# Edge-gated graph layer with pre-layernorm, mean aggregation and residual output projection

A Trainium2 kernel in raw Bass, and a series of changes to it. Each change is traced through the code, then its result is given.

The vector, scalar and sync engines first normalise the node rows into `h_dram`. From the sorted destinations the vector and sync engines also derive the lowest node and the node span of each of the 403 blocks of 1024 edges. For every block the tensor engine then runs two small matmuls with Gelu after each on the scalar engine, followed by a folded last matmul that gives the edge scores, while GpSimd gathers source rows into an eight-slot ring. The vector engine multiplies scores by rows, and one-hot matmuls reduce the messages into a 64-column window that is added into `acc`; the branch `wide` loops over several windows when a block spans more nodes. A final pass projects `acc`, divides by the counts and adds the residual. All order between engines comes from explicit semaphores, with one semaphore per ring slot for the DMAs.

## The reference

~~~python
import numpy as np
import jax
import jax.numpy as jnp
def _softmax(x, axis=-1):
    return jax.nn.softmax(x, axis=axis)
def _gelu(x):
    return jax.nn.gelu(x, approximate=True)
def _silu(x):
    return jax.nn.silu(x)
def _sigmoid(x):
    return jax.nn.sigmoid(x)
def _layernorm(x, axis=-1, eps=1e-05):
    m = jnp.mean(x, axis=axis, keepdims=True)
    v = jnp.var(x, axis=axis, keepdims=True)
    return (x - m) / jnp.sqrt(v + eps)
def _scatter_add(tgt, idx, src, axis=0):
    return tgt.at[idx].add(src)
def _segment_sum(src, seg, n):
    return jax.ops.segment_sum(src, seg, n)
kernel_name = 'mk_gnn_preln_d1_gnn_r8_15a96f'
def setup_inputs(seed: int=0):
    np.random.seed(seed)
    _w = jnp.asarray
    def _rec_inputs():
        import jax
        import jax.numpy as jnp
        _gk = jax.random.key(seed)
        x = -0.0005121 + 1.001 * jax.random.normal(jax.random.fold_in(_gk, 1), (12500, 64), jnp.float32)
        _s = jax.random.randint(jax.random.fold_in(_gk, 2), (200000,), 0, 12500, jnp.int32)
        _d = jax.random.randint(jax.random.fold_in(_gk, 3), (200000,), 0, 12500, jnp.int32)
        _loop = jnp.arange(12500, dtype=jnp.int32)
        src = jnp.concatenate([_s, _d, _loop])
        dst = jnp.concatenate([_d, _s, _loop])
        _o = jnp.argsort(dst, stable=True)
        src = src[_o]
        dst = dst[_o]
        edge_attr_32 = -5.3897e-05 + 0.999841 * jax.random.normal(jax.random.fold_in(_gk, 11), (412500, 32), jnp.float32)
        return (x, src, dst, edge_attr_32)
    x, src, dst, edge_attr_32 = _rec_inputs()
    def _L0_gnn_setup():
        import jax, jax.numpy as jnp
        import numpy as np
        N = 6250
        E = 100000
        IN_DIM = 64
        OUT_DIM = 64
        PE_DIM = 32
        HID = 64
        gelu = lambda t: jax.nn.gelu(t, approximate=False)
        key = jax.random.key(seed)
        ks = jax.random.split(key, 12)
        def lin(k, fan_in, fan_out):
            bound = 1.0 / np.sqrt(fan_in)
            kw, kb = jax.random.split(k)
            W = jax.random.uniform(kw, (fan_in, fan_out), jnp.float32, -bound, bound)
            b = jax.random.uniform(kb, (fan_out,), jnp.float32, -bound, bound)
            return (W, b)
        x = jax.random.normal(ks[0], (N, IN_DIM), jnp.float32)
        pe_val = jax.random.normal(ks[1], (E, PE_DIM), jnp.float32)
        pe_index = jax.random.randint(ks[2], (2, E), 0, N, jnp.int64 if jax.config.jax_enable_x64 else jnp.int32)
        W0, b0 = lin(ks[3], PE_DIM, HID)
        W1, b1 = lin(ks[4], HID, HID)
        W2, b2 = lin(ks[5], HID, HID)
        W3, b3 = lin(ks[6], HID, IN_DIM)
        Wo, bo = lin(ks[7], IN_DIM, OUT_DIM)
        return {'x': x, 'pe_val': pe_val, 'pe_index': pe_index, 'W0': W0, 'b0': b0, 'W1': W1, 'b1': b1, 'W2': W2, 'b2': b2, 'W3': W3, 'b3': b3, 'Wo': Wo, 'bo': bo}
    _L0_gnn_all = _L0_gnn_setup()
    _L0_gnn_in = {k: v for k, v in _L0_gnn_all.items() if k in ('W0', 'b0', 'W1', 'b1', 'W2', 'b2', 'W3', 'b3', 'Wo', 'bo')}
    del _L0_gnn_all
    return {'x': x, 'src': src, 'dst': dst, 'edge_attr_32': edge_attr_32, 'L0_gnn_W0': _L0_gnn_in['W0'], 'L0_gnn_b0': _L0_gnn_in['b0'], 'L0_gnn_W1': _L0_gnn_in['W1'], 'L0_gnn_b1': _L0_gnn_in['b1'], 'L0_gnn_W2': _L0_gnn_in['W2'], 'L0_gnn_b2': _L0_gnn_in['b2'], 'L0_gnn_W3': _L0_gnn_in['W3'], 'L0_gnn_b3': _L0_gnn_in['b3'], 'L0_gnn_Wo': _L0_gnn_in['Wo'], 'L0_gnn_bo': _L0_gnn_in['bo']}
def reference(x, src, dst, edge_attr_32, L0_gnn_W0, L0_gnn_b0, L0_gnn_W1, L0_gnn_b1, L0_gnn_W2, L0_gnn_b2, L0_gnn_W3, L0_gnn_b3, L0_gnn_Wo, L0_gnn_bo):
    import jax
    import jax.numpy as jnp
    def _L0_gnn_ref(x, pe_val, pe_index, W0, b0, W1, b1, W2, b2, W3, b3, Wo, bo):
        import jax, jax.numpy as jnp
        import numpy as np
        N = 6250
        E = 100000
        IN_DIM = 64
        OUT_DIM = 64
        PE_DIM = 32
        HID = 64
        gelu = lambda t: jax.nn.gelu(t, approximate=False)
        h0 = pe_val @ W0 + b0
        h = gelu(h0) @ W1 + b1
        h = gelu(h) @ W2 + b2
        h0 = h0 + h
        score = h0 @ W3 + b3
        src, dst = (pe_index[0], pe_index[1])
        msg = x[src] * score
        n = x.shape[0]
        sums = jax.ops.segment_sum(msg, dst, num_segments=n)
        cnt = jax.ops.segment_sum(jnp.ones((msg.shape[0], 1), msg.dtype), dst, num_segments=n)
        wV = sums / jnp.maximum(cnt, 1.0)
        return wV @ Wo + bo
    edge_index = jnp.stack([src, dst])
    h = jnp.maximum(_layernorm(x, axis=-1), 0.0)
    x = x + _L0_gnn_ref(h, edge_attr_32, edge_index, L0_gnn_W0, L0_gnn_b0, L0_gnn_W1, L0_gnn_b1, L0_gnn_W2, L0_gnn_b2, L0_gnn_W3, L0_gnn_b3, L0_gnn_Wo, L0_gnn_bo)
    return x
_drawn_inputs = setup_inputs
def setup_inputs(seed=0):
    import zlib
    import numpy as np
    out = dict(_drawn_inputs(seed))
    spreads = {}
    factors = {'L0_gnn_b0': 4.477,
     'L0_gnn_W1': 8.0,
     'L0_gnn_b1': 8.0,
     'L0_gnn_W2': 8.0,
     'L0_gnn_b2': 4.844,
     'L0_gnn_b3': 3.051}
    for name, (base, spread) in spreads.items():
        noise = np.random.default_rng([zlib.crc32(name.encode()), seed]).standard_normal(out[name].shape)
        drawn = base * np.exp(spread * noise) if base else spread * noise
        out[name] = jnp.asarray(drawn.astype(out[name].dtype))
    for name, factor in factors.items():
        out[name] = (out[name] * factor).astype(out[name].dtype)
    return out
~~~

## The kernel

This version passes the check below.

~~~python
from contextlib import ExitStack
import concourse.bass as bass
from concourse import mybir
F32 = mybir.dt.float32
I32 = mybir.dt.int32
ALU = mybir.AluOpType
ACT = mybir.ActivationFunctionType
AX_X = mybir.AxisListType.X
P = 128
N = 12500
D = 64
DE = 32
E = 412500
TILES = 8
HALF = TILES // 2 * P
BLOCK = TILES * P
NB = -(-E // BLOCK)
LAST_TILES = TILES // 2 + -(-(E - (NB - 1) * BLOCK - HALF) // P) if E > (NB - 1) * BLOCK + HALF else TILES
WIN = 64
DC = D + 1
NP = 125
NC = N // NP
EPS = 1e-5
G_RING = 8
IN_RING = 4
RAW = 4
LN_ROWS = 25
CHUNKS = -(-NB // P)
C_W1 = 0
C_W0 = C_W1 + P
C_FOLD = C_W0 + P
C_W3 = C_FOLD + D + DE + 1
C_B0 = C_W3 + D
C_B1 = C_B0 + 1
C_WO = C_B1 + 1
C_E = C_WO + DC
C_B3 = C_E + D + DE + 1
C_BO = C_B3 + D
C_ALL = C_BO + D
def edge_gated_layer(nc, x, edges, src, dst, dst_rows, weights, out):
    with ExitStack() as ctx:
        def sb(name, shape, dt=F32):
            return ctx.enter_context(nc.sbuf_tensor(name, shape, dt))
        def psum(name):
            return ctx.enter_context(nc.psum_tensor(name, [P, 512], F32))
        def sem(name):
            return ctx.enter_context(nc.semaphore(name))
        h_dram = nc.dram_tensor("h_rows", [N, D], F32, kind="Internal").ap()
        bounds_dram = nc.dram_tensor("block_bounds", [2, CHUNKS * P], I32, kind="Internal").ap()
        wp = sb("wp", [P, C_ALL])
        w_last = sb("w_last", [D + DE + 1, D])
        w1 = wp[:, C_W1:C_W1 + P]
        w0 = wp[0:2 * DE, C_W0:C_W0 + P]
        b0 = wp[:, C_B0:C_B0 + 1]
        b1 = wp[:, C_B1:C_B1 + 1]
        wo = wp[0:DC, C_WO:C_WO + DC]
        bo = wp[0:NP, C_BO:C_BO + D]
        xs = sb("xs", [NP, NC, D])
        acc = sb("acc", [DC, N + WIN])
        ln_d = sb("ln_d", [P, 4, LN_ROWS, D])
        ln_sq = sb("ln_sq", [P, 2, LN_ROWS, D])
        ln_sum = sb("ln_sum", [P, 4, LN_ROWS])
        ln_var = sb("ln_var", [P, 4, LN_ROWS])
        ln_std = sb("ln_std", [P, 4, LN_ROWS])
        dst_i = sb("dst_i", [P, NB, TILES], I32)
        dst_rel = dst_i[:, :, :].bitcast(F32)
        rows_i = sb("rows_i", [P, 2, BLOCK], I32)
        bounds = sb("bounds", [P, 2, CHUNKS], I32)
        base_b = sb("base_b", [P, NB], I32)
        top = sb("top", [1, NB], I32)
        span = sb("span", [1, NB], I32)
        widest = sb("widest", [1, 1], I32)
        iota_i = sb("iota_i", [P, WIN], I32)
        iota = sb("iota", [P, WIN])
        idx = sb("idx", [P, G_RING, TILES], I32)
        pair = sb("pair", [2 * DE, IN_RING, HALF])
        act_in = sb("act_in", [D + DE + 1, IN_RING, 2, HALF])
        g1 = sb("g1", [P, 2, HALF])
        rows = sb("rows", [P, G_RING, TILES, D])
        hot = sb("hot", [P, 2, TILES, WIN])
        msg = sb("msg", [P, 2, TILES, DC])
        shifted = sb("shifted", [P, TILES])
        ps_h0 = [psum("ps_h0a"), psum("ps_h0b")]
        ps_h1 = [psum("ps_h1a"), psum("ps_h1b")]
        ps_s = [psum("ps_sa"), psum("ps_sb")]
        ps_w = [psum("ps_wa"), psum("ps_wb")]
        x_in = [sem(f"x_in{c}") for c in range(4)]
        weights_in = sem("weights_in")
        rows_in = [sem(f"rows_in{c}") for c in range(2)]
        bounds_out = sem("bounds_out")
        base_in = sem("base_in")
        dst_in = sem("dst_in")
        h_out = sem("h_out")
        y_out = sem("y_out")
        set_up = sem("set_up")
        ln_step = sem("ln_step")
        ln_centred = sem("ln_centred")
        ln_squared = sem("ln_squared")
        ln_var_ready = sem("ln_var_ready")
        ln_std_ready = sem("ln_std_ready")
        h_ready = sem("h_ready")
        raw_ready = sem("raw_ready")
        fold_done = sem("fold_done")
        w_last_ready = sem("w_last_ready")
        bounds_step = sem("bounds_step")
        bounds_ready = sem("bounds_ready")
        plan_ready = sem("plan_ready")
        pair_in = [sem(f"pair_in{s}") for s in range(IN_RING)]
        attr_in = [sem(f"attr_in{s}") for s in range(IN_RING)]
        idx_in = [sem(f"idx_in{s}") for s in range(G_RING)]
        gathered = [sem(f"gathered{s}") for s in range(G_RING)]
        h0_done = sem("h0_done")
        g1_done = sem("g1_done")
        h1_done = sem("h1_done")
        g2_done = sem("g2_done")
        score_done = sem("score_done")
        gathers_begun = sem("gathers_begun")
        added = sem("added")
        msg_done = sem("msg_done")
        sums_done = sem("sums_done")
        acc_done = sem("acc_done")
        win_hot = sem("win_hot")
        win_shift = sem("win_shift")
        windows_ended = sem("windows_ended")
        win_sums = sem("win_sums")
        x_biased = sem("x_biased")
        proj_done = sem("proj_done")
        cnt_ready = sem("cnt_ready")
        y_mul = sem("y_mul")
        y_ready = sem("y_ready")
        x_nodes = x.rearrange("(p c) d -> p c d", p=NP)
        h_nodes = h_dram.rearrange("(p c) d -> p c d", p=NP)
        y_nodes = out.rearrange("(p c) d -> p c d", p=NP)
        LN_STEPS = NC // LN_ROWS
        jobs = [(LN_ROWS, NP)] * LN_STEPS + [(RAW * TILES // 2, P)] * 2
        ln_y = ln_d[0:NP, :, :, :].rearrange("p k n d -> p (k n) d")
        PER = 512 // DC
        groups = [(c, min(PER, NC - c)) for c in range(0, NC, PER)]
        banks = [ps_h0[0], ps_h1[0], ps_h0[1], ps_h1[1]]
        def blocks_loop(eng, first, end, unroll, step):
            turns = (end - first) // unroll
            with eng.Fori(0, turns) as i:
                for u in range(unroll):
                    step(i * unroll + (first + u), first + u)
            for b in range(first + turns * unroll, end):
                step(b, b)
        def uses(b, ring):
            return (b >> ring.bit_length() - 1) + 1
        def tiles_of(b):
            return LAST_TILES if isinstance(b, int) and b == NB - 1 else TILES
        block = ctx.enter_context(nc.Block())
        @block.sync
        def _(sp):
            def load_idx(b, s):
                sp.dma_start(idx[:, s % G_RING, :], src[one(b), :, :].rearrange("o p t -> p (o t)")
                             ).then_inc(idx_in[s % G_RING], 16)
            def load_pair(b, s):
                sp.dma_start(pair[:, s % IN_RING, :],
                             edges[one(b), :, :, :].rearrange("o g f j -> (o g f) j")
                             ).then_inc(pair_in[s % IN_RING], 16)
            def load_attr(b, s):
                sp.dma_start(act_in[D:D + DE, s % IN_RING, :, :],
                             edges[one(b), :, :, :].rearrange("o g f j -> f (o g) j")
                             ).then_inc(attr_in[s % IN_RING], 16)
            for b in range(G_RING):
                load_idx(b, b)
            for c in range(LN_STEPS):
                cols = slice(c * LN_ROWS, (c + 1) * LN_ROWS)
                sp.dma_start(xs[:, cols, :], x_nodes[:, cols, :]).then_inc(x_in[c], 16)
            sp.dma_start(wp[:, :], weights).then_inc(weights_in, 16)
            for b in range(2):
                load_pair(b, b)
                load_attr(b, b)
            sp.dma_start(dst_i[:, :, :], dst).then_inc(dst_in, 16)
            for c in range(CHUNKS):
                n = len(range(c, NB, CHUNKS))
                if c >= 2:
                    sp.wait_ge(bounds_step, 1 + 2 * (c - 1))
                sp.dma_start(rows_i[0:n, c % 2, :], dst_rows[c:NB:CHUNKS, :]
                             ).then_inc(rows_in[c % 2], 16)
            for b in range(2, IN_RING):
                load_pair(b, b)
                load_attr(b, b)
            sp.wait_ge(bounds_step, 1 + 2 * CHUNKS)
            sp.dma_start(bounds_dram.rearrange("m (p c) -> p m c", p=P), bounds[:, :, :]
                         ).then_inc(bounds_out, 16)
            sp.wait_ge(bounds_out, 16)
            sp.dma_start(base_b[:, :], bounds_dram[0:1, 0:NB].broadcast_to([P, NB])
                         ).then_inc(base_in, 16)
            sp.dma_start(top[:, :], bounds_dram[1:2, 0:NB]).then_inc(base_in, 16)
            def ahead(b, s):
                sp.wait_ge(h0_done, b + 1)
                load_pair(b + IN_RING, s + IN_RING)
                sp.wait_ge(score_done, b + 1)
                load_attr(b + IN_RING, s + IN_RING)
            def ahead_all(b, s):
                ahead(b, s)
                sp.wait_ge(gathered[s % G_RING], uses(b, G_RING) * 16 * TILES)
                load_idx(b + G_RING, s + G_RING)
            blocks_loop(sp, 0, NB - G_RING, G_RING, ahead_all)
            for b in range(NB - G_RING, NB - IN_RING):
                ahead(b, b)
            done = 0
            for q in range(4):
                upto = (len(groups) * (q + 1)) // 4
                sp.wait_ge(y_ready, upto)
                c0 = groups[done][0]
                c1 = groups[upto - 1][0] + groups[upto - 1][1]
                sp.dma_start(y_nodes[:, c0:c1, :], ln_y[:, c0:c1, :]).then_inc(y_out, 16)
                done = upto
            sp.wait_ge(y_out, 16 * 4)
            sp.wait_ge(h_out, 16 * LN_STEPS)
        @block.gpsimd
        def _(pool):
            pool.iota(iota_i[:, :], pattern=[[1, WIN]], base=0, channel_multiplier=0
                      ).then_inc(set_up, 1)
            def gather(b, s, table):
                slot = s % G_RING
                pool.wait_ge(idx_in[slot], uses(b, G_RING) * 16)
                pool.sem_inc(gathers_begun, 1)
                for t in range(tiles_of(b)):
                    pool.indirect_dma_start(
                        rows[:, slot, t, :], None, table,
                        bass.IndirectOffsetOnAxis(ap=idx[:, slot, t:t + 1], axis=0),
                    ).then_inc(gathered[slot], 16)
            for b in range(RAW):
                gather(b, b, x)
            pool.wait_ge(h_out, 16 * LN_STEPS)
            for b in range(RAW, G_RING):
                gather(b, b, h_dram)
            def gather_ahead(b, s):
                pool.wait_ge(msg_done, b + 1)
                gather(b + G_RING, s + G_RING, h_dram)
            blocks_loop(pool, 0, NB - G_RING, G_RING, gather_ahead)
            for k, (c, n) in enumerate(groups):
                pool.wait_ge(y_mul, k + 1)
                if k == 0:
                    pool.wait_ge(x_biased, 1)
                pool.tensor_tensor(ln_y[:, c:c + n, :], ln_y[:, c:c + n, :], xs[:, c:c + n, :],
                                   ALU.add).then_inc(y_ready, 1)
        @block.scalar
        def _(act):
            def ln_act(k, n, parts):
                act.wait_ge(ln_centred, k + 1)
                if k >= 2:
                    act.wait_ge(ln_var_ready, k - 1)
                act.activation(ln_sq[0:parts, k % 2, 0:n, :], ln_d[0:parts, k % 4, 0:n, :],
                               ACT.Square).then_inc(ln_squared, 1)
            def ln_root(k, n, parts):
                act.wait_ge(ln_var_ready, k + 1)
                act.activation(ln_std[0:parts, k % 4, 0:n], ln_var[0:parts, k % 4, 0:n],
                               ACT.Sqrt).then_inc(ln_std_ready, 1)
            def store_h(k):
                act.wait_ge(h_ready, k + 1)
                cols = slice(k * LN_ROWS, (k + 1) * LN_ROWS)
                act.dma_start(h_nodes[:, cols, :], ln_d[0:NP, k % 4, :, :]).then_inc(h_out, 16)
            for k in range(LN_STEPS + 1):
                if k < LN_STEPS:
                    ln_act(k, *jobs[k])
                if k >= 1:
                    ln_root(k - 1, *jobs[k - 1])
                if k >= 2:
                    store_h(k - 2)
            store_h(LN_STEPS - 1)
            for k in range(LN_STEPS, len(jobs)):
                ln_act(k, *jobs[k])
                ln_root(k, *jobs[k])
            act.wait_ge(weights_in, 16)
            def gelus(b, s):
                act.wait_ge(h0_done, b + 1)
                act.activation(g1[:, s % 2, :], ps_h0[s % 2][:, :], ACT.Gelu, bias=b0
                               ).then_inc(g1_done, 1)
                act.wait_ge(h1_done, b + 1)
                for g in range(2):
                    act.activation(act_in[0:D, s % IN_RING, g, :],
                                   ps_h1[s % 2][g * D:(g + 1) * D, :], ACT.Gelu,
                                   bias=wp[g * D:(g + 1) * D, C_B1:C_B1 + 1]
                                   ).then_inc(g2_done, 1)
            blocks_loop(act, 0, NB, IN_RING, gelus)
        @block.tensor
        def _(pe):
            pe.wait_ge(weights_in, 16)
            pe.matmul(ps_s[0][0:D + DE + 1, 0:D], wp[:, C_FOLD:C_FOLD + D + DE + 1],
                      wp[:, C_W3:C_W3 + D], start=True, stop=False)
            pe.matmul(ps_s[0][0:D + DE + 1, 0:D], wp[0:1, C_E:C_E + D + DE + 1],
                      wp[0:1, C_B3:C_B3 + D], start=False, stop=True).then_inc(fold_done, 1)
            pe.wait_ge(w_last_ready, 1)
            pe.wait_ge(set_up, 2)
            def first(b, s):
                pe.wait_ge(pair_in[s % IN_RING], uses(b, IN_RING) * 16)
                pe.matmul(ps_h0[s % 2][:, :], w0, pair[:, s % IN_RING, :], start=True, stop=True
                          ).then_inc(h0_done, 1)
            def second_and_last(b, s):
                pe.wait_ge(g1_done, b + 1)
                pe.matmul(ps_h1[s % 2][:, :], w1, g1[:, s % 2, :], start=True, stop=True
                          ).then_inc(h1_done, 1)
                pe.wait_ge(attr_in[s % IN_RING], uses(b, IN_RING) * 16)
                pe.wait_ge(g2_done, (b + 1) * 2)
                for t in range(TILES):
                    g, j = t % 2, t // 2
                    last = pe.matmul(ps_s[s % 2][:, t * D:(t + 1) * D],
                                     act_in[:, s % IN_RING, g, j * P:(j + 1) * P],
                                     w_last[:, :], start=(t == 0), stop=(t == TILES - 1),
                                     skip_group_check=True)
                last.then_inc(score_done, 1)
            def sums(b, s, window, onehot):
                n = tiles_of(b)
                for t in range(n):
                    last = pe.matmul(window, msg[:, s % 2, t, :], onehot[:, t, :],
                                     start=(t == 0), stop=(t == n - 1))
                return last
            def narrow(b, s):
                pe.wait_ge(msg_done, b + 1)
                sums(b, s, ps_w[s % 2][0:DC, 0:WIN], hot[:, s % 2, :, :]).then_inc(sums_done, 1)
            def wide(b, s):
                pe.wait_ge(msg_done, b + 1)
                spanned = pe.value_load(span[0:1, one(b)], min_val=0, max_val=N)
                with pe.Fori(0, (spanned >> 6) + 1) as w:
                    pe.wait_ge(win_hot, w + 1)
                    sums(b, s, ps_w[0][0:DC, 0:WIN], hot[:, 0, :, :]).then_inc(win_sums, 1)
            def program(summed):
                first(0, 0)
                second_and_last(0, 0)
                def step(b, s):
                    first(b, s)
                    summed(b - 1, s - 1)
                    second_and_last(b, s)
                blocks_loop(pe, 1, NB, IN_RING, step)
                summed(NB - 1, NB - 1)
            pe.wait_ge(plan_ready, 1)
            flag = pe.value_load(widest[0:1, 0:1], min_val=0, max_val=N)
            with pe.If(flag < WIN):
                program(narrow)
            with pe.Else():
                program(wide)
            pe.wait_ge(acc_done, 1)
            for k, (c, n) in enumerate(groups):
                if k >= len(banks):
                    pe.wait_ge(y_mul, k - len(banks) + 1)
                for j in range(n):
                    last = pe.matmul(banks[k % 4][0:NP, j * DC:(j + 1) * DC],
                                     acc[:, c + j:c + j + (NP - 1) * NC + 1:NC], wo,
                                     start=(j == 0), stop=(j == n - 1), skip_group_check=True)
                last.then_inc(proj_done, 1)
        @block.vector
        def _(dve):
            own = [0]
            def chained(ins):
                own[0] += 1
                ins.then_inc(ln_step, 1)
                dve.wait_ge(ln_step, own[0])
            dve.memset(act_in[D + DE:D + DE + 1, :, :, :], 1.0)
            dve.memset(msg[:, :, :, D:DC], 1.0)
            dve.memset(bounds[:, :, :], 0).then_inc(bounds_step, 1)
            dve.wait_ge(set_up, 1)
            dve.tensor_copy(iota[:, :], iota_i[:, :]).then_inc(set_up, 1)
            def source(k):
                if k < LN_STEPS:
                    return xs[:, k * LN_ROWS:(k + 1) * LN_ROWS, :]
                n = jobs[k][0]
                flat = rows[:, 0:RAW, :, :].rearrange("p b t d -> p (b t) d")
                return flat[:, (k - LN_STEPS) * n:(k - LN_STEPS + 1) * n, :]
            def centre(k):
                n, parts = jobs[k]
                d, s = ln_d[0:parts, k % 4, 0:n, :], ln_sum[0:parts, k % 4, 0:n]
                if k < LN_STEPS:
                    dve.wait_ge(x_in[k], 16)
                else:
                    per = RAW // (len(jobs) - LN_STEPS)
                    for b in range((k - LN_STEPS) * per, (k - LN_STEPS + 1) * per):
                        dve.wait_ge(gathered[b], 16 * TILES)
                    dve.wait_ge(h_out, 16 * LN_STEPS)
                chained(dve.tensor_reduce(s, source(k), AX_X, ALU.add))
                chained(dve.tensor_scalar(s, s, 1.0 / D, None, ALU.mult))
                dve.tensor_tensor(d, source(k), s.unsqueeze(2).to_broadcast([parts, n, D]),
                                  ALU.subtract).then_inc(ln_centred, 1)
            def variance(k):
                n, parts = jobs[k]
                v = ln_var[0:parts, k % 4, 0:n]
                dve.wait_ge(ln_squared, k + 1)
                chained(dve.tensor_reduce(v, ln_sq[0:parts, k % 2, 0:n, :], AX_X, ALU.add))
                dve.tensor_scalar(v, v, 1.0 / D, EPS, ALU.mult, ALU.add).then_inc(ln_var_ready, 1)
            def finish(k):
                n, parts = jobs[k]
                d, r = ln_d[0:parts, k % 4, 0:n, :], ln_std[0:parts, k % 4, 0:n]
                dve.wait_ge(ln_std_ready, k + 1)
                dve.wait_ge(ln_centred, k + 1)
                chained(dve.reciprocal(r, r))
                to = d if k < LN_STEPS else source(k)
                dve.scalar_tensor_tensor(out=to, in0=d, scalar=0.0,
                                         in1=r.unsqueeze(2).to_broadcast([parts, n, D]),
                                         op0=ALU.max, op1=ALU.mult
                                         ).then_inc(h_ready if k < LN_STEPS else raw_ready, 1)
            centre(0)
            for k in range(LN_STEPS):
                if k + 1 < LN_STEPS:
                    centre(k + 1)
                variance(k)
                finish(k)
            for c in range(CHUNKS):
                n = len(range(c, NB, CHUNKS))
                dve.wait_ge(rows_in[c % 2], 16 * (c // 2 + 1))
                if c == 0:
                    dve.wait_ge(bounds_step, 1)
                dve.tensor_reduce(bounds[0:n, 0, c:c + 1], rows_i[0:n, c % 2, :], AX_X, ALU.min
                                  ).then_inc(bounds_step, 1)
                dve.tensor_reduce(bounds[0:n, 1, c:c + 1], rows_i[0:n, c % 2, :], AX_X, ALU.max
                                  ).then_inc(bounds_step, 1)
            dve.wait_ge(fold_done, 1)
            dve.tensor_copy(w_last[:, :], ps_s[0][0:D + DE + 1, 0:D]).then_inc(w_last_ready, 1)
            for k in range(LN_STEPS, len(jobs)):
                centre(k)
                variance(k)
                finish(k)
            dve.wait_ge(base_in, 32)
            chained(dve.tensor_tensor(span[:, :], top[:, :], base_b[0:1, :], ALU.subtract))
            dve.tensor_reduce(widest[:, :], span[:, :], AX_X, ALU.max).then_inc(plan_ready, 1)
            dve.wait_ge(dst_in, 16)
            chained(dve.tensor_tensor(dst_rel, dst_i[:, :, :],
                                      base_b[:, :].unsqueeze(2).to_broadcast([P, NB, TILES]),
                                      ALU.subtract))
            chained(dve.memset(acc[:, :], 0.0))
            dve.wait_ge(set_up, 2)
            dve.wait_ge(raw_ready, len(jobs) - LN_STEPS)
            dve.wait_ge(plan_ready, 1)
            def bias_residual():
                dve.tensor_tensor(xs[:, :, :], xs[:, :, :],
                                  bo.unsqueeze(1).to_broadcast([NP, NC, D]), ALU.add
                                  ).then_inc(x_biased, 1)
            iota_tiles = iota[:, :].unsqueeze(1).to_broadcast([P, TILES, WIN])
            def one_hot(to, rel):
                return dve.tensor_tensor(to, rel.unsqueeze(2).to_broadcast([P, TILES, WIN]),
                                         iota_tiles, ALU.is_equal)
            def message(b, s):
                dve.wait_ge(score_done, b + 1)
                n = tiles_of(b)
                dve.wait_ge(gathered[s % G_RING], (uses(b, G_RING) - 1) * 16 * TILES + 16 * n)
                dve.tensor_tensor(msg[:, s % 2, 0:n, 0:D],
                                  ps_s[s % 2][:, 0:n * D].rearrange("p (t d) -> p t d", d=D),
                                  rows[:, s % G_RING, 0:n, :], ALU.mult).then_inc(msg_done, 1)
            def rel_of(b):
                return dst_rel[:, one(b), :].rearrange("p o t -> p (o t)")
            def add_window(b, s):
                base = dve.value_load(base_b[0:1, one(b)], min_val=0, max_val=N - 1)
                dve.wait_ge(sums_done, b + 1)
                if s > 0:
                    dve.wait_ge(added, b)
                place = acc[:, bass.ds(base, WIN)]
                dve.tensor_tensor(place, place, ps_w[s % 2][0:DC, 0:WIN], ALU.add
                                  ).then_inc(added, 1)
            def narrow(b, s):
                one_hot(hot[:, s % 2, :, :], rel_of(b))
                message(b, s)
            def program_narrow():
                narrow(0, 0)
                narrow(1, 1)
                add_window(0, 0)
                bias_residual()
                def step(b, s):
                    narrow(b, s)
                    add_window(b - 1, s - 1)
                blocks_loop(dve, 2, NB, G_RING, step)
                add_window(NB - 1, NB - 1)
                dve.wait_ge(added, NB)
            def wide(b, s):
                message(b, s)
                base = dve.value_load(base_b[0:1, one(b)], min_val=0, max_val=N - 1)
                spanned = dve.value_load(span[0:1, one(b)], min_val=0, max_val=N)
                dve.tensor_copy(shifted[:, :], rel_of(b)).then_inc(win_shift, 1)
                with dve.Fori(0, (spanned >> 6) + 1) as w:
                    dve.wait_ge(win_shift, w * 2 + 1)
                    one_hot(hot[:, 0, :, :], shifted[:, :]).then_inc(win_hot, 1)
                    dve.wait_ge(win_hot, w + 1)
                    dve.tensor_scalar(shifted[:, :], shifted[:, :], float(-WIN), None, ALU.add
                                      ).then_inc(win_shift, 1)
                    dve.wait_ge(win_sums, w + 1)
                    at = nc.s_assert_within(
                        base + w * WIN, min_val=0, max_val=N,
                        skip_runtime_bounds_check_because="w * WIN is at most the block's span")
                    place = acc[:, bass.ds(at, WIN)]
                    dve.tensor_tensor(place, place, ps_w[0][0:DC, 0:WIN], ALU.add
                                      ).then_inc(win_shift, 1)
                dve.wait_ge(win_shift, ((spanned >> 6) + 1) * 2 + 1)
                dve.sem_inc(windows_ended, 1)
                dve.sem_clear(win_shift)
                dve.sem_clear(win_hot)
                dve.sem_clear(win_sums)
            flag = dve.value_load(widest[0:1, 0:1], min_val=0, max_val=N)
            with dve.If(flag < WIN):
                program_narrow()
            with dve.Else():
                bias_residual()
                blocks_loop(dve, 0, NB, G_RING, wide)
            dve.sem_inc(acc_done, 1)
            for k, (c, n) in enumerate(groups):
                dve.wait_ge(proj_done, k + 1)
                got = banks[k % 4][0:NP, 0:n * DC].rearrange("p (j d) -> p j d", d=DC)
                cnt = ln_sum[0:NP, k % 4, 0:n]
                chained(dve.tensor_scalar(cnt.unsqueeze(2), got[:, :, D:DC], 1.0, None, ALU.max))
                chained(dve.reciprocal(cnt, cnt))
                dve.tensor_tensor(ln_y[:, c:c + n, :], got[:, :, 0:D],
                                  cnt.unsqueeze(2).to_broadcast([NP, n, D]), ALU.mult
                                  ).then_inc(y_mul, 1)
def one(b):
    return bass.ds(b, 1)
def kernel(x, src, dst, edge_attr_32, L0_gnn_W0, L0_gnn_b0, L0_gnn_W1, L0_gnn_b1, L0_gnn_W2,
           L0_gnn_b2, L0_gnn_W3, L0_gnn_b3, L0_gnn_Wo, L0_gnn_bo):
    import numpy as np
    import concourse.bacc as bacc
    from concourse.bass_utils import run_bass_kernel_spmd
    def padded(a, value):
        out = np.full((NB * BLOCK, *a.shape[1:]), value, a.dtype)
        out[:E] = a
        return out
    src, dst = np.asarray(src), np.asarray(dst)
    edges = padded(np.asarray(edge_attr_32), 0).reshape(NB, 2, HALF, DE).transpose(0, 1, 3, 2)
    tiled = lambda a: a.reshape(NB, 2, TILES // 2, P).transpose(0, 3, 2, 1).reshape(NB, P, TILES)
    dst_all = padded(dst, N)
    w = np.zeros((P, C_ALL), np.float32)
    for g in range(2):
        w[g * D:(g + 1) * D, C_W1 + g * D:C_W1 + (g + 1) * D] = L0_gnn_W1
        w[g * DE:(g + 1) * DE, C_W0 + g * D:C_W0 + (g + 1) * D] = L0_gnn_W0
        w[g * D:(g + 1) * D, C_W3:C_W3 + D] = L0_gnn_W3
        w[g * D:(g + 1) * D, C_B0] = L0_gnn_b0
        w[g * D:(g + 1) * D, C_B1] = L0_gnn_b1
    w[0:D, C_FOLD:C_FOLD + D] = np.asarray(L0_gnn_W2).T
    w[0:D, C_FOLD + D:C_FOLD + D + DE] = np.asarray(L0_gnn_W0).T
    w[0:D, C_FOLD + D + DE] = L0_gnn_b0
    w[D:2 * D, C_FOLD + D + DE] = L0_gnn_b2
    w[0:D, C_WO:C_WO + D] = L0_gnn_Wo
    w[D, C_WO + D] = 1.0
    w[0, C_E + D + DE] = 1.0
    w[0, C_B3:C_B3 + D] = L0_gnn_b3
    w[:, C_BO:C_BO + D] = L0_gnn_bo
    arrays = {
        "x": np.ascontiguousarray(x),
        "edges": np.ascontiguousarray(edges),
        "src": np.ascontiguousarray(tiled(padded(src, 0))),
        "dst": np.ascontiguousarray(tiled(dst_all).transpose(1, 0, 2)),
        "dst_rows": dst_all.reshape(NB, BLOCK),
        "weights": w,
    }
    nc = bacc.Bacc("TRN2", target_bir_lowering=False, num_devices=1)
    args = {n: nc.dram_tensor(f"in_{n}", a.shape, mybir.dt.from_np(a.dtype), kind="ExternalInput").ap()
            for n, a in arrays.items()}
    out = nc.dram_tensor("out", (N, D), F32, kind="ExternalOutput").ap()
    edge_gated_layer(nc, **args, out=out)
    got = run_bass_kernel_spmd(nc, [{f"in_{n}": a for n, a in arrays.items()}], core_ids=[0])
    return got.results[0]["out"]
~~~

## The check

Each version is built for the chip and then run in the instruction-level simulator with its race detector on. The run must end, and the outputs must be finite and agree with the reference within bounds. A version can fail by a data race (a PSUM bank conflict among them), a semaphore race, a deadlock, NaN or inf, wrong values, a read of memory that it has not written, or a refusal by the build. The simulator fills memory that was never written with NaN and refuses most reads of bytes that still belong to an earlier tile.

## Change 1, to the kernel above

This one passes the check and is taken as given; a later change starts from it.

~~~diff
--- before.py
+++ after.py
@@ -467,7 +467,7 @@
                 base = dve.value_load(base_b[0:1, one(b)], min_val=0, max_val=N - 1)
                 spanned = dve.value_load(span[0:1, one(b)], min_val=0, max_val=N)
                 dve.tensor_copy(shifted[:, :], rel_of(b)).then_inc(win_shift, 1)
-                with dve.Fori(0, (spanned >> 6) + 1) as w:
+                with dve.Fori(0, (spanned >> WIN.bit_length() - 1) + 1) as w:
                     dve.wait_ge(win_shift, w * 2 + 1)
                     one_hot(hot[:, 0, :, :], shifted[:, :]).then_inc(win_hot, 1)
                     dve.wait_ge(win_hot, w + 1)
@@ -480,7 +480,7 @@
                     place = acc[:, bass.ds(at, WIN)]
                     dve.tensor_tensor(place, place, ps_w[0][0:DC, 0:WIN], ALU.add
                                       ).then_inc(win_shift, 1)
-                dve.wait_ge(win_shift, ((spanned >> 6) + 1) * 2 + 1)
+                dve.wait_ge(win_shift, ((spanned >> WIN.bit_length() - 1) + 1) * 2 + 1)
                 dve.sem_inc(windows_ended, 1)
                 dve.sem_clear(win_shift)
                 dve.sem_clear(win_hot)
~~~

## Change 2, on top of change 1

~~~diff
--- before.py
+++ after.py
@@ -23,7 +23,7 @@
 EPS = 1e-5
 G_RING = 8
 IN_RING = 4
-RAW = 4
+RAW = 6
 LN_ROWS = 25
 CHUNKS = -(-NB // P)
 C_W1 = 0
@@ -79,6 +79,7 @@
         rows = sb("rows", [P, G_RING, TILES, D])
         hot = sb("hot", [P, 2, TILES, WIN])
         msg = sb("msg", [P, 2, TILES, DC])
+        fill = sb("fill", [P, 2])
         shifted = sb("shifted", [P, TILES])
         ps_h0 = [psum("ps_h0a"), psum("ps_h0b")]
         ps_h1 = [psum("ps_h1a"), psum("ps_h1b")]
@@ -93,6 +94,9 @@
         h_out = sem("h_out")
         y_out = sem("y_out")
         set_up = sem("set_up")
+        fill_ready = sem("fill_ready")
+        ones_ready = sem("ones_ready")
+        acc_zero = sem("acc_zero")
         ln_step = sem("ln_step")
         ln_centred = sem("ln_centred")
         ln_squared = sem("ln_squared")
@@ -132,7 +136,7 @@
         h_nodes = h_dram.rearrange("(p c) d -> p c d", p=NP)
         y_nodes = out.rearrange("(p c) d -> p c d", p=NP)
         LN_STEPS = NC // LN_ROWS
-        jobs = [(LN_ROWS, NP)] * LN_STEPS + [(RAW * TILES // 2, P)] * 2
+        jobs = [(LN_ROWS, NP)] * LN_STEPS + [(2 * TILES, P)] * (RAW // 2)
         ln_y = ln_d[0:NP, :, :, :].rearrange("p k n d -> p (k n) d")
         PER = 512 // DC
         groups = [(c, min(PER, NC - c)) for c in range(0, NC, PER)]
@@ -254,6 +258,10 @@
                 act.wait_ge(h_ready, k + 1)
                 cols = slice(k * LN_ROWS, (k + 1) * LN_ROWS)
                 act.dma_start(h_nodes[:, cols, :], ln_d[0:NP, k % 4, :, :]).then_inc(h_out, 16)
+            act.wait_ge(fill_ready, 1)
+            act.activation(act_in[D + DE:D + DE + 1, :, :, :].rearrange("p s g j -> p (s g j)"),
+                           fill[D + DE:D + DE + 1, 1:2].to_broadcast([1, IN_RING * 2 * HALF]),
+                           ACT.Copy).then_inc(ones_ready, 1)
             for k in range(LN_STEPS + 1):
                 if k < LN_STEPS:
                     ln_act(k, *jobs[k])
@@ -262,6 +270,8 @@
                 if k >= 2:
                     store_h(k - 2)
             store_h(LN_STEPS - 1)
+            act.activation(acc[:, :], fill[0:DC, 0:1].to_broadcast([DC, N + WIN]), ACT.Copy
+                           ).then_inc(acc_zero, 1)
             for k in range(LN_STEPS, len(jobs)):
                 ln_act(k, *jobs[k])
                 ln_root(k, *jobs[k])
@@ -285,24 +295,25 @@
             pe.matmul(ps_s[0][0:D + DE + 1, 0:D], wp[0:1, C_E:C_E + D + DE + 1],
                       wp[0:1, C_B3:C_B3 + D], start=False, stop=True).then_inc(fold_done, 1)
             pe.wait_ge(w_last_ready, 1)
-            pe.wait_ge(set_up, 2)
+            pe.wait_ge(ones_ready, 1)
             def first(b, s):
                 pe.wait_ge(pair_in[s % IN_RING], uses(b, IN_RING) * 16)
                 pe.matmul(ps_h0[s % 2][:, :], w0, pair[:, s % IN_RING, :], start=True, stop=True
                           ).then_inc(h0_done, 1)
-            def second_and_last(b, s):
+            def second(b, s):
                 pe.wait_ge(g1_done, b + 1)
                 pe.matmul(ps_h1[s % 2][:, :], w1, g1[:, s % 2, :], start=True, stop=True
                           ).then_inc(h1_done, 1)
+            def last(b, s):
                 pe.wait_ge(attr_in[s % IN_RING], uses(b, IN_RING) * 16)
                 pe.wait_ge(g2_done, (b + 1) * 2)
                 for t in range(TILES):
                     g, j = t % 2, t // 2
-                    last = pe.matmul(ps_s[s % 2][:, t * D:(t + 1) * D],
-                                     act_in[:, s % IN_RING, g, j * P:(j + 1) * P],
-                                     w_last[:, :], start=(t == 0), stop=(t == TILES - 1),
-                                     skip_group_check=True)
-                last.then_inc(score_done, 1)
+                    mm = pe.matmul(ps_s[s % 2][:, t * D:(t + 1) * D],
+                                   act_in[:, s % IN_RING, g, j * P:(j + 1) * P],
+                                   w_last[:, :], start=(t == 0), stop=(t == TILES - 1),
+                                   skip_group_check=True)
+                mm.then_inc(score_done, 1)
             def sums(b, s, window, onehot):
                 n = tiles_of(b)
                 for t in range(n):
@@ -315,17 +326,23 @@
             def wide(b, s):
                 pe.wait_ge(msg_done, b + 1)
                 spanned = pe.value_load(span[0:1, one(b)], min_val=0, max_val=N)
-                with pe.Fori(0, (spanned >> 6) + 1) as w:
+                with pe.Fori(0, (spanned >> WIN.bit_length() - 1) + 1) as w:
                     pe.wait_ge(win_hot, w + 1)
                     sums(b, s, ps_w[0][0:DC, 0:WIN], hot[:, 0, :, :]).then_inc(win_sums, 1)
             def program(summed):
                 first(0, 0)
-                second_and_last(0, 0)
+                second(0, 0)
+                first(1, 1)
+                last(0, 0)
                 def step(b, s):
-                    first(b, s)
+                    second(b, s)
+                    first(b + 1, s + 1)
                     summed(b - 1, s - 1)
-                    second_and_last(b, s)
-                blocks_loop(pe, 1, NB, IN_RING, step)
+                    last(b, s)
+                blocks_loop(pe, 1, NB - 1, IN_RING, step)
+                second(NB - 1, NB - 1)
+                summed(NB - 2, NB - 2)
+                last(NB - 1, NB - 1)
                 summed(NB - 1, NB - 1)
             pe.wait_ge(plan_ready, 1)
             flag = pe.value_load(widest[0:1, 0:1], min_val=0, max_val=N)
@@ -349,7 +366,8 @@
                 own[0] += 1
                 ins.then_inc(ln_step, 1)
                 dve.wait_ge(ln_step, own[0])
-            dve.memset(act_in[D + DE:D + DE + 1, :, :, :], 1.0)
+            dve.memset(fill[:, 0:1], 0.0)
+            dve.memset(fill[:, 1:2], 1.0).then_inc(fill_ready, 1)
             dve.memset(msg[:, :, :, D:DC], 1.0)
             dve.memset(bounds[:, :, :], 0).then_inc(bounds_step, 1)
             dve.wait_ge(set_up, 1)
@@ -419,7 +437,7 @@
             chained(dve.tensor_tensor(dst_rel, dst_i[:, :, :],
                                       base_b[:, :].unsqueeze(2).to_broadcast([P, NB, TILES]),
                                       ALU.subtract))
-            chained(dve.memset(acc[:, :], 0.0))
+            dve.wait_ge(acc_zero, 1)
             dve.wait_ge(set_up, 2)
             dve.wait_ge(raw_ready, len(jobs) - LN_STEPS)
             dve.wait_ge(plan_ready, 1)
~~~

The change raises `RAW` to 6, moves the fills of `acc` and `act_in`'s ones row to the scalar engine, and issues `first` one block ahead. Two things are to be checked: whether each overwrite of `ps_h0`, `ps_h1`, `g1` and `ps_s` follows its last reader in the new order, and whether `fill_ready`, `ones_ready` and `acc_zero` order each fill before its readers.

`first(b + 1)` overwrites the `ps_h0` bank of block b - 1; `second(b)`, just ahead, waits for `g1_done` b + 1, so that Gelu has read it. `second(b)` overwrites the `ps_h1` bank of block b - 2, after `last(b - 1)` waited for `g2_done` 2b. The scalar engine refills a half of `g1` for block b after its `h1_done` wait of b; matmuls complete in program order (the Trainium skill, "TensorE: Matmul & The Clock Gate"), so `second(b - 2)` has read it. `last(b)` follows `summed(b - 1)`, whose `msg_done` wait of b covers the reader of `ps_s` for block b - 2. The peeled tail keeps this order for 401 and 402.

The `fill` memsets sit in the strict FIFO vector queue, and `fill_ready` is raised by the second. The scalar engine waits for it before both fills. The tensor engine waits for `ones_ready` before any `act_in` matmul, and the vector engine waits for `acc_zero` before adding into `acc`.

With `RAW` 6 there are three raw jobs of two blocks, 16 rows each, and `raw_ready` is awaited at 3.

Verdict: it passes the check.

Result: the version passed the check.

## Change 3, to the kernel above

~~~diff
--- before.py
+++ after.py
@@ -114,14 +114,12 @@
         h1_done = sem("h1_done")
         g2_done = sem("g2_done")
         score_done = sem("score_done")
-        gathers_begun = sem("gathers_begun")
         added = sem("added")
         msg_done = sem("msg_done")
         sums_done = sem("sums_done")
         acc_done = sem("acc_done")
         win_hot = sem("win_hot")
         win_shift = sem("win_shift")
-        windows_ended = sem("windows_ended")
         win_sums = sem("win_sums")
         x_biased = sem("x_biased")
         proj_done = sem("proj_done")
@@ -173,16 +171,16 @@
                 load_attr(b, b)
             sp.dma_start(dst_i[:, :, :], dst).then_inc(dst_in, 16)
             for c in range(CHUNKS):
-                n = len(range(c, NB, CHUNKS))
+                n = min(P, NB - c * P)
                 if c >= 2:
                     sp.wait_ge(bounds_step, 1 + 2 * (c - 1))
-                sp.dma_start(rows_i[0:n, c % 2, :], dst_rows[c:NB:CHUNKS, :]
+                sp.dma_start(rows_i[0:n, c % 2, :], dst_rows[c * P:c * P + n, :]
                              ).then_inc(rows_in[c % 2], 16)
             for b in range(2, IN_RING):
                 load_pair(b, b)
                 load_attr(b, b)
             sp.wait_ge(bounds_step, 1 + 2 * CHUNKS)
-            sp.dma_start(bounds_dram.rearrange("m (p c) -> p m c", p=P), bounds[:, :, :]
+            sp.dma_start(bounds_dram.rearrange("m (c p) -> p m c", p=P), bounds[:, :, :]
                          ).then_inc(bounds_out, 16)
             sp.wait_ge(bounds_out, 16)
             sp.dma_start(base_b[:, :], bounds_dram[0:1, 0:NB].broadcast_to([P, NB])
@@ -217,7 +215,6 @@
             def gather(b, s, table):
                 slot = s % G_RING
                 pool.wait_ge(idx_in[slot], uses(b, G_RING) * 16)
-                pool.sem_inc(gathers_begun, 1)
                 for t in range(tiles_of(b)):
                     pool.indirect_dma_start(
                         rows[:, slot, t, :], None, table,
@@ -398,7 +395,7 @@
                 variance(k)
                 finish(k)
             for c in range(CHUNKS):
-                n = len(range(c, NB, CHUNKS))
+                n = min(P, NB - c * P)
                 dve.wait_ge(rows_in[c % 2], 16 * (c // 2 + 1))
                 if c == 0:
                     dve.wait_ge(bounds_step, 1)
@@ -474,14 +471,11 @@
                     dve.tensor_scalar(shifted[:, :], shifted[:, :], float(-WIN), None, ALU.add
                                       ).then_inc(win_shift, 1)
                     dve.wait_ge(win_sums, w + 1)
-                    at = nc.s_assert_within(
-                        base + w * WIN, min_val=0, max_val=N,
-                        skip_runtime_bounds_check_because="w * WIN is at most the block's span")
+                    at = dve.snap(base + w * WIN, min_val=0, max_val=N)
                     place = acc[:, bass.ds(at, WIN)]
                     dve.tensor_tensor(place, place, ps_w[0][0:DC, 0:WIN], ALU.add
                                       ).then_inc(win_shift, 1)
                 dve.wait_ge(win_shift, ((spanned >> 6) + 1) * 2 + 1)
-                dve.sem_inc(windows_ended, 1)
                 dve.sem_clear(win_shift)
                 dve.sem_clear(win_hot)
                 dve.sem_clear(win_sums)
~~~

The change assigns consecutive blocks to each bounds chunk, removes `gathers_begun` and `windows_ended`, and forms the window address with `dve.snap`. Two things are to be checked: whether the `rows_i` load, the reductions and the `bounds_dram` store agree on which block each partition and chunk holds, and whether `at` is a legal in-range offset into `acc` on every turn of the window loop.

`NB` is 403 and `CHUNKS` is 4. Both loops now use `n` = 128, 128, 128 and 19, and the load takes `dst_rows[c * P:c * P + n, :]`, so partition p of chunk c holds block 128c + p. The store view `"m (c p) -> p m c"` puts it at that index, so the three sites agree on the block.

The same view decides the layout of the transfer. Its last dimension is c, and consecutive c lie 128 elements apart in `bounds_dram`, 512 bytes for 4-byte integers. The Trainium skill's "DMA: Bandwidth & Descriptors" states that a strided last dimension lowers to one descriptor per element: 1024 single values here, where `"m (p c) -> p m c"` had 256 runs of four. The build refuses this `dma_start`, since nothing in the kernel permits it. On the chip the bytes would land correctly, only slowly.

The window start is in range: `base + w * WIN` is at most `base` plus the span, hence at most N, and `acc` has N + 64 columns. Neither removed semaphore had a waiter. The sync engine's store stops the build.

Verdict: the build refuses it.

Result: the version was refused by the build.

~~~text
ValueError: Your last dimension for block_bounds ap.ap=[[1, 128], [128, 8]] isn't contiguous! This results in O(n) DMAs for 1 element each. Fix or silence with `dma_start(..., allow_slow_non_contiguous=True)` or `with nc.allow_non_contiguous_dma(reason=...)`, which add [1, 1] padding
  line 541, in kernel: edge_gated_layer(nc, **args, out=out)
  line 150, in edge_gated_layer: @block.sync
  line 183, in _: sp.dma_start(bounds_dram.rearrange("m (c p) -> p m c", p=P), bounds[:, :, :]
~~~

## Change 4, on top of change 2

~~~diff
--- before.py
+++ after.py
@@ -166,11 +166,12 @@
                 sp.dma_start(act_in[D:D + DE, s % IN_RING, :, :],
                              edges[one(b), :, :, :].rearrange("o g f j -> f (o g) j")
                              ).then_inc(attr_in[s % IN_RING], 16)
-            for b in range(G_RING):
-                load_idx(b, b)
+            load_idx(0, 0)
             for c in range(LN_STEPS):
                 cols = slice(c * LN_ROWS, (c + 1) * LN_ROWS)
                 sp.dma_start(xs[:, cols, :], x_nodes[:, cols, :]).then_inc(x_in[c], 16)
+            for b in range(1, G_RING):
+                load_idx(b, b)
             sp.dma_start(wp[:, :], weights).then_inc(weights_in, 16)
             for b in range(2):
                 load_pair(b, b)
@@ -485,7 +486,7 @@
                 base = dve.value_load(base_b[0:1, one(b)], min_val=0, max_val=N - 1)
                 spanned = dve.value_load(span[0:1, one(b)], min_val=0, max_val=N)
                 dve.tensor_copy(shifted[:, :], rel_of(b)).then_inc(win_shift, 1)
-                with dve.Fori(0, (spanned >> WIN.bit_length() - 1) + 1) as w:
+                with dve.Fori(0, (spanned >> 6) + 1) as w:
                     dve.wait_ge(win_shift, w * 2 + 1)
                     one_hot(hot[:, 0, :, :], shifted[:, :]).then_inc(win_hot, 1)
                     dve.wait_ge(win_hot, w + 1)
@@ -498,7 +499,7 @@
                     place = acc[:, bass.ds(at, WIN)]
                     dve.tensor_tensor(place, place, ps_w[0][0:DC, 0:WIN], ALU.add
                                       ).then_inc(win_shift, 1)
-                dve.wait_ge(win_shift, ((spanned >> WIN.bit_length() - 1) + 1) * 2 + 1)
+                dve.wait_ge(win_shift, ((spanned >> 6) + 1) * 2 + 1)
                 dve.sem_inc(windows_ended, 1)
                 dve.sem_clear(win_shift)
                 dve.sem_clear(win_hot)
~~~

The change issues all but the first `load_idx` after the `xs` loads and writes the vector engine's window shift as 6 again. Two things are to be checked: whether the vector and tensor engines' `wide` loops take the same number of turns, and whether each `idx` slot is still loaded once, with `idx_in` at the count its gather waits for.

The vector engine's `wide` now takes `(spanned >> 6) + 1` turns. The tensor engine's `wide` has `spanned >> WIN.bit_length() - 1`, where `-` binds tighter than `>>` and 7 - 1 is 6. Both load `span[0:1, one(b)]`, so both take the same T turns. `win_hot` and `win_sums` each reach T against waits of `w + 1`, and `win_shift` reaches 1 + 2T, the value of the closing wait.

`load_idx(0, 0)` and the loop `range(1, G_RING)` together fill slots 0 to 7 once each. The sync engine has no wait before or between these transfers and the `xs` loads, so none can be held up by a gather. Each slot has its own `idx_in`, raised by 16, and the gathers of blocks 0 to 7 wait for exactly 16.

Reloads are untouched: `ahead_all` runs for blocks 0 to 394 and loads 8 to 402 only after `gathered` shows that the slot's eight gathers landed, each adding another 16 to that slot's `idx_in`. The counts hold in both places.

Verdict: it passes the check.

Result: the version passed the check.
